# A change to a kernel

A Trainium2 kernel in raw Bass for eight cores. Each change is traced through the code before it is run; then its result is given, and at the end why.

## The inputs

From the reference program:

~~~python
kernel_name = 'mk_seq_postln_d1_jaxref_1024_f8151c'
def setup_inputs(seed: int = 0):
    np.random.seed(seed)
    _w = jnp.asarray
    def _L0_attn_setup():
        import jax, jax.numpy as jnp
        import numpy as np
        B, T = (4, 2048)
        D_MODEL = 1024
        N_HEADS = 8
        HEAD_DIM = 256
        KV_LRANK = 64
        def _orthogonalize_per_head(w):
            chunks = w.reshape(N_HEADS, HEAD_DIM, D_MODEL)
            def ns(m):
                A = m @ m.T
                Bm = 1.5 * jnp.eye(HEAD_DIM, dtype=m.dtype) - 0.5 * A
                return Bm @ m
            return jax.vmap(ns)(chunks).reshape(w.shape)
        key = jax.random.key(seed)
        ks = jax.random.split(key, 6)
        def lin(k, out_dim, in_dim):
            bound = 1.0 / np.sqrt(in_dim)
            return jax.random.uniform(k, (out_dim, in_dim), jnp.float32, -bound, bound)
        Wq = _orthogonalize_per_head(lin(ks[0], N_HEADS * HEAD_DIM, D_MODEL))
        return {'x': jax.random.normal(ks[1], (B, T, D_MODEL), jnp.float32), 'Wq': Wq, 'Wkv_down': lin(ks[2], KV_LRANK, D_MODEL), 'Wk_up': lin(ks[3], N_HEADS * HEAD_DIM, KV_LRANK), 'Wv_up': lin(ks[4], N_HEADS * HEAD_DIM, KV_LRANK), 'Wo': lin(ks[5], D_MODEL, N_HEADS * HEAD_DIM)}
    _L0_attn_in = _L0_attn_setup()
    def _L0_ffn_setup():
        import jax, jax.numpy as jnp
        import numpy as np
        LORA_DIM = 16
        LORA_TOKEN_INDEX = 1
        B, S, D, H = (4, 2048, 1024, 4096)
        key = jax.random.key(seed)
        ks = jax.random.split(key, 6)
        x = jax.random.normal(ks[0], (B, S, D), dtype=jnp.float32)
        W1 = jax.random.normal(ks[1], (H, D), dtype=jnp.float32) * 0.02
        b1 = jnp.zeros((H,), dtype=jnp.float32)
        W2 = jax.random.normal(ks[2], (D, H), dtype=jnp.float32) * 0.02
        b2 = jnp.zeros((D,), dtype=jnp.float32)
        scale = jnp.asarray(0.001, dtype=jnp.float32)
        return {'x': x, 'W1': W1, 'b1': b1, 'W2': W2, 'b2': b2, 'scale': scale}
    _L0_ffn_in = _L0_ffn_setup()
    _d = {
        "L0_attn_x": _L0_attn_in["x"],
        "L0_attn_Wq": _L0_attn_in["Wq"],
        "L0_attn_Wkv_down": _L0_attn_in["Wkv_down"],
        "L0_attn_Wk_up": _L0_attn_in["Wk_up"],
        "L0_attn_Wv_up": _L0_attn_in["Wv_up"],
        "L0_attn_Wo": _L0_attn_in["Wo"],
        "L0_ffn_W1": _L0_ffn_in["W1"],
        "L0_ffn_b1": _L0_ffn_in["b1"],
        "L0_ffn_W2": _L0_ffn_in["W2"],
        "L0_ffn_b2": _L0_ffn_in["b2"],
        "L0_ffn_scale": _L0_ffn_in["scale"],
    }
    _x0 = _d["L0_attn_x"]
    _d["L0_attn_x"] = jax.random.normal(jax.random.fold_in(jax.random.key(seed), 1), (8, 2048, 1024), dtype=_x0.dtype)
    del _x0
    return _d
~~~

## The kernel

This version passes the check below. Parts that the changes do not touch are left out, as marked.

~~~python
import numpy as np
import concourse.bass as bass
import concourse.mybir as mybir
from concourse.bass_utils import run_bass_kernel_spmd
F32 = mybir.dt.float32
F32R = mybir.dt.float32r
BF16 = mybir.dt.bfloat16
AF = mybir.ActivationFunctionType
ALU = mybir.AluOpType
AX = mybir.AxisListType
D, T, H, LR, FF = 1024, 2048, 8, 64, 4096
DC = D // 128
QBS = 512
NQB = T // QBS
KC = T // 128
HCN = FF // 128
LN_EPS = 1e-5
U_CLAMP = 80.0
AL = 64.0
NU = 256
NM = 2 * HCN
NT = 32
HS = 5
def ge(e, sem, v):
    if v > 0:
        e.wait_ge(sem, v)
def u_on_act(n):
    return n % 8 in (0, 2, 3, 5, 6)
N_ACT_U = [sum(u_on_act(i) for i in range(n + 1)) for n in range(NU)]
N_DVE_U = [sum(not u_on_act(i) for i in range(n + 1)) for n in range(NU)]
ZB0 = [(0, 0), (0, 1), (0, 2), (0, 3), (1, 0), (1, 1), (1, 2), (1, 3), (2, 0), (2, 1), (3, 0), (3, 1),
       (2, 2), (2, 3), (3, 2), (3, 3)]
ZB1 = [(tq, cp) for tq in range(4) for cp in range(4)]
def build_nc():
    nc = bass.Bass("TRN2", target_bir_lowering=False, detect_race_conditions=False)
    def din(name, shape):
        return nc.dram_tensor(name, shape, F32, kind="ExternalInput").ap()
    xT = din("xT", [NQB, 128, DC, QBS])
    xtok = din("xtok", [T, D])
    wq = din("wq", [4, 128, 4, D])
    wku = din("wku", [128, 16, 128])
    wvu = din("wvu", [128, 16, 128])
    wkv = din("wkv", [128, DC, LR])
    wo = din("wo", [4, 128, 4, D])
    w1 = din("w1", [HCN, 128, DC, 128])
    w2 = din("w2", [8, 2, 128, 4, 512])
    b1c = din("b1c", [128, HCN])
    b2r = din("b2r", [1, D])
    scl = din("scl", [1, 1])
    out = nc.dram_tensor("out", [T, D], F32, kind="ExternalOutput").ap()
    z1d = nc.dram_tensor("z1d", [T, D], F32, kind="Internal").ap()
    evd = nc.dram_tensor("evd", [4, 4, 256], F32, kind="Internal").ap()
    base = 16640
    def at(name, shape, dt, off):
        return nc.alloc_sbuf_tensor_at(name, shape, dt, offset=base + off)
    idn = at("idn", [128, 128], F32, 0)
    b1s = at("b1s", [128, HCN], F32, 512)
    oddc = at("oddc", [128, DC, 8], F32, 640)
    z1cols = at("z1cols", [128, DC, 16], F32, 896)
    e1b = at("e1b", [128, 2, 128], F32, 1408)
    masks = at("masks", [128, 2, 128], BF16, 1408)
    bst = at("bst", [128, 8, 2, 6], F32, 2432)
    mv = at("mv", [128, 8, 2], F32, 2816)
    rsd = at("rsd", [128, 8], F32, 2880)
# ... lines 65 to 70 left out
    QS = at("QS", [128, NQB, H, QBS], F32R, 3584)
    WQ = at("WQ", [128, 2, 4, D], F32, 3584)
    AT = at("AT", [128, 4, D], F32, 36352)
    WKU = at("WKU", [128, 16, 128], F32, 52736)
    ZM = at("ZM", [128, 2, DC, 2, 512], F32R, 3584)
    KST = at("KST", [128, T], F32R, 69120)
    KVT = at("KVT", [128, KC, 2, 192], F32R, 77312)
    AM = at("AM", [128, 2, DC, 512], F32R, 101888)
    XM = at("XM", [128, 12, 2, 512], F32R, 134656)
    XR = at("XR", [128, 4, 2, 512], F32, 183808)
    KVS = at("KVS", [64, 2, 512], F32, 200192)
    WKV = at("WKV", [128, DC, LR], F32, 204288)
    WKM = at("WKM", [128, 2, DC, LR], F32R, 206336)
    SQK = at("SQK", [128, 2, 512], BF16, 200192)
    SQ = at("SQ", [128, 2, 512], BF16, 210432)
    KTD = at("KTD", [128, 512], F32, 134656)
    ET = at("ET", [128, 4, 1024], F32, 101888)
    EV = at("EV", [128, 4, 1024], F32R, 101888)
    EU = at("EU", [128, 3, 1024], F32R, 118272)
    DT = at("DT", [128, 512], F32, 130560)
    U32 = at("U32", [128, 512], F32, 132608)
    UM = at("UM", [128, 4, 2, 512], F32R, 134656)
    BT = at("BT", [128, 4, 2, D], F32R, 151040)
    XT = at("XT", [128, 4, D], F32, 183808)
    WO = at("WO", [128, 4, D], F32, 183808)
    ZS0 = at("ZS0", [128, 4, D], F32, 183808)
    WVU = at("WVU", [128, 16, 128], F32, 200192)
    HM = at("HM", [128, HS, 2, 1024], F32R, 69120)
    ZS1 = at("ZS1", [128, 2, D], F32, 69120 + 2 * 8192)
    W1R = [at("W1R0", [128, DC, 128], F32, 200192), at("W1R1", [128, DC, 128], F32, 110080)]
    W1M = [at("W1M0", [128, 2, DC, 128], F32R, 204288), at("W1M1", [128, 2, DC, 128], F32R, 114176)]
    W2R = at("W2R", [128, 4, 512], F32, 122368)
    E2 = at("E2", [128, 2, 512], F32, 130560)
    W2M = [at("W2M0", [128, 4, 2, 512], F32R, 134656), at("W2M1", [128, 4, 2, 512], F32R, 183808)]
    ACC = at("ACC", [128, 8, D], F32, 151040)
    S = [nc.alloc_psum_tensor("S0", [128, 1024], F32), nc.alloc_psum_tensor("S1", [128, 1024], F32)]
    P4 = [nc.alloc_psum_tensor(f"P{i}", [128, 512], F32) for i in range(4)]
    PU = P4[0:3]
    PY = P4[3]
    def sem(name):
        return nc.alloc_semaphore(name)
    s_c0, s_c1, s_wvu, s_wo, s_xt = sem("s_c0"), sem("s_c1"), sem("s_wvu"), sem("s_wo"), sem("s_xt")
    s_wq = [sem(f"s_wq{i}") for i in range(2)]
    s_x = [sem(f"s_x{i}") for i in range(4)]
    s_zst, s_evd = sem("s_zst"), sem("s_evd")
    s_out = [sem(f"s_out_{i}") for i in range(8)]
    s_zs0 = [sem(f"s_zs0_{i}") for i in range(2)]
    s_zs1 = sem("s_zs1")
    s_w1 = [sem(f"s_w1_{i}") for i in range(2)]
    s_w2 = [sem(f"s_w2_{i}") for i in range(4)]
    s_e2 = [sem(f"s_e2_{i}") for i in range(2)]
    s_acc = sem("s_acc")
    s_b2 = [sem(f"s_b2_{i}") for i in range(8)]
    pe_at, pe_tr, pe_kv, pe_kn, pe_kt, pe_q, pe_qn = (sem("pe_at"), sem("pe_tr"), sem("pe_kv"), sem("pe_kn"),
                                                     sem("pe_kt"), sem("pe_q"), sem("pe_qn"))
    pe_S, pe_pv, pe_bt, pe_y, pe_z1, pe_zb = (sem("pe_S"), sem("pe_pv"), sem("pe_bt"), sem("pe_y"),
                                             sem("pe_z1"), sem("pe_zb"))
    pe_F, pe_t = sem("pe_F"), sem("pe_t")
    a_at, a_au, a_xa, a_kst, a_kvs, a_sqk, a_qa, a_sqq = (sem("a_at"), sem("a_au"), sem("a_xa"), sem("a_kst"),
                                                        sem("a_kvs"), sem("a_sqk"), sem("a_qa"), sem("a_sqq"))
    a_wk, a_kt = sem("a_wk"), sem("a_kt")
    a_exp, a_eu, a_den, a_ua, a_btu, a_rs = (sem("a_exp"), sem("a_eu"), sem("a_den"), sem("a_ua"), sem("a_btu"),
                                            sem("a_rs"))
    a_za, a_gelu, a_ha, a_w1u, a_w2u, a_r2 = (sem("a_za"), sem("a_gelu"), sem("a_ha"), sem("a_w1u"), sem("a_w2u"),
                                             sem("a_r2"))
    v_wk, v_av, v_xq, v_kst, v_km, v_qq, v_qm, v_kt, v_nb = (sem("v_wk"), sem("v_av"), sem("v_xq"), sem("v_kst"),
                                                          sem("v_km"), sem("v_qq"), sem("v_qm"), sem("v_kt"),
                                                          sem("v_nb"))
    v_eu, v_ev, v_rc, v_u32, v_uq, v_btv, v_r1, v_st, v_z, v_zc = (
        sem("v_eu"), sem("v_ev"), sem("v_rc"), sem("v_u32"), sem("v_uq"), sem("v_btv"), sem("v_r1"), sem("v_st"),
        sem("v_z"), sem("v_zc"))
    v_zq, v_w1f, v_w1v, v_w2f, v_w2v, v_hq, v_add, v_s2, v_n2 = (
        sem("v_zq"), sem("v_w1f"), sem("v_w1v"), sem("v_w2f"), sem("v_w2v"), sem("v_hq"), sem("v_add"),
        sem("v_s2"), sem("v_n2"))
    g_c, g_idn = sem("g_c"), sem("g_idn")
    def f(ap):
        return ap.bitcast(F32)
    def xslot(tb, c):
        return (tb * DC + c) % 12
    def z_out(tq, cp, m):
        h, r = tq // 2, (tq % 2) * 256
        return ZM[:, h, 2 * cp:2 * cp + 2, m, r:r + 256]
    def pv_head(n):
        return n // 8
    def hd(i):
        return PU[i % 3]
    def sync_program(e):
        e.dma_start(out=WKU[:], in_=wku).then_inc(s_c0, 16)
        e.dma_start(out=WKV[:], in_=wkv).then_inc(s_c0, 16)
        def load_wq(p):
            for j in range(4):
                e.dma_start(out=WQ[:, p % 2, j, :], in_=wq[p, :, j, :]).then_inc(s_wq[p % 2], 16)
        def load_x(k):
            tb, j = divmod(k, 4)
            ge(e, v_xq, 2 * (k - 4) + 2)
            e.dma_start(out=XR[:, k % 4, :, :], in_=xT[tb, :, 2 * j:2 * j + 2, :]).then_inc(s_x[k % 4], 16)
        load_wq(0)
        load_wq(1)
        e.dma_start(out=b1s[:], in_=b1c).then_inc(s_c1, 16)
        e.dma_start(out=sclc[:], in_=bass.AP(tensor=scl.tensor, offset=scl.offset,
                                             ap=[[0, 128], [1, 1]])).then_inc(s_c1, 16)
        e.wait_ge(pe_at, 1)
        load_wq(2)
        for k in range(4):
            load_x(k)
        e.wait_ge(pe_at, 2)
        load_wq(3)
        for k in range(4, 16):
            load_x(k)
        e.wait_ge(pe_q, 16)
        e.wait_ge(pe_kt, 4)
        e.dma_start(out=WVU[:], in_=wvu).then_inc(s_wvu, 16)
        for p in range(4):
            if p == 0:
                e.wait_ge(v_xq, 32)
            else:
                e.wait_ge(pe_bt, 2 * p)
            for j in range(4):
                e.dma_start(out=WO[:, j, :], in_=wo[p, :, j, :]).then_inc(s_wo, 16)
        def load_xt(qi):
            for t in range(4):
                r = (qi * 4 + t) * 128
                e.dma_start(out=XT[:, t, :], in_=xtok[r:r + 128, :]).then_inc(s_xt, 16)
        e.wait_ge(pe_bt, 8)
        load_xt(0)
        e.wait_ge(s_zst, 64)
        e.wait_ge(pe_z1, 1)
        load_xt(1)
        def load_w1(m):
            hc = m % HCN
            s = m % 2
            if m == 0:
                e.wait_ge(pe_bt, 8)
                e.wait_ge(s_zst, 64)
            elif m == 1:
                e.wait_ge(pe_pv, 255)
            else:
                e.wait_ge(v_w1v, m - 1)
            e.dma_start(out=W1R[s][:], in_=w1[hc]).then_inc(s_w1[s], 16)
            tok = 1 + 2 * (hc // 8)
            src = z1d[tok:tok + 1, (hc % 8) * 128:(hc % 8 + 1) * 128]
            e.dma_start(out=e1b[:, s, :], in_=bass.AP(tensor=src.tensor, offset=src.offset,
                                                      ap=[[0, 128], [1, 128]])).then_inc(s_w1[s], 16)
        def load_w2(tau):
            g, half = divmod(tau % 16, 2)
            for k in range(4):
                if tau == 0:
                    if k == 0:
                        e.wait_ge(pe_pv, NU)
                else:
                    e.wait_ge(v_w2v, 4 * (tau - 1) + k + 1)
                e.dma_start(out=W2R[:, k, :], in_=w2[g, half, :, k, :]).then_inc(s_w2[k], 16)
        def load_e2(tau):
            g, half = divmod(tau % 16, 2)
            if tau < 2:
                e.wait_ge(v_uq, 16)
            else:
                e.wait_ge(v_w2f, 8 * (tau - 1))
            if tau == 0:
                e.wait_ge(s_evd, 256)
            for ii in range(2):
                src = evd[2 * half + ii, g // 2, :]
                e.dma_start(out=E2[:, tau % 2, ii * 256:(ii + 1) * 256],
                            in_=bass.AP(tensor=src.tensor, offset=src.offset,
                                        ap=[[0, 128], [1, 256]])).then_inc(s_e2[tau % 2], 16)
        load_w1(0)
        e.wait_ge(s_zst, 128)
        load_xt(2)
        e.wait_ge(s_zst, 192)
        for t in range(8):
            if t >= 4:
                e.wait_ge(pe_zb, 4 * (t // 2 - 1))
            e.dma_start(out=ZS0[:, t % 4, :], in_=z1d[t * 128:(t + 1) * 128, :]).then_inc(s_zs0[(t // 2) % 2], 16)
        load_w1(1)
        load_w2(0)
        e.wait_ge(pe_zb, 16)
        load_xt(3)
        load_e2(0)
        load_e2(1)
        load_w1(2)
        load_w1(3)
        load_w2(1)
        load_w1(4)
        load_w1(5)
        load_e2(2)
        load_w2(2)
        load_w1(6)
        for G in range(15):
            load_w1(4 * G + 7)
            if G < 14 and G != 7:
                load_w1(4 * G + 8)
            load_e2(2 * G + 3)
            load_w2(2 * G + 3)
            if G == 7:
                load_w1(4 * G + 8)
            if G < 14:
                load_e2(2 * G + 4)
                load_w2(2 * G + 4)
                load_w1(4 * G + 9)
                load_w1(4 * G + 10)
        for t in range(8):
            e.wait_ge(s_out[t], 32)
        e.nop()
    def tensor_program(e):
        def at_pair(p):
            e.wait_ge(s_wq[p % 2], 64 * (p // 2 + 1))
            if p == 0:
                e.wait_ge(s_c0, 32)
            ge(e, a_at, p - 1)
            for half in range(2):
                for j in range(4):
                    mm = e.matmul(S[p % 2][:, half * 512:(half + 1) * 512], WKU[:, 4 * p + j, :],
                                  WQ[:, p % 2, j, half * 512:(half + 1) * 512], start=(j == 0), stop=(j == 3))
            mm.then_inc(pe_at)
        def tr_pair(p):
            e.wait_ge(a_at, p + 1)
            if p == 0:
                e.wait_ge(g_idn, 2)
            for half in range(2):
                b = 2 * p + half
                ge(e, v_av, b - 1)
                for j in range(4):
                    c = 4 * half + j
                    mm = e.transpose(PU[b % 2][:, j * 128:(j + 1) * 128], AT[:, p, c * 128:(c + 1) * 128], idn[:])
                mm.then_inc(pe_tr)
# ... lines 296 to 334 left out
        def qn(n):
            e.wait_ge(a_sqq, n + 1)
            ge(e, v_qm, n)
            e.matmul(S[0][:, 0:512], masks[:, 0, :], SQ[:, n % 2, :], start=True, stop=True)
            e.matmul(S[0][:, 512:1024], masks[:, 1, :], SQ[:, n % 2, :], start=True, stop=True).then_inc(pe_qn)
# ... lines 340 to 357 left out
        def scores(n):
            qi, h, kk = n // 64, (n // 8) % 8, n % 8
            if n == 0:
                e.wait_ge(v_qm, 16)
                e.wait_ge(v_kst, 4)
                e.wait_ge(a_kst, 4)
                e.wait_ge(v_qq, 32)
            if n == 1:
                e.wait_ge(v_kt, 4)
                e.wait_ge(a_kt, 2)
            ge(e, a_exp, n - 1)
            for j in range(2):
                k0 = (2 * kk + j) * 128
                mm = e.matmul(S[n % 2][:, j * 512:(j + 1) * 512], KST[:, k0:k0 + 128], QS[:, qi, h, :],
                              start=True, stop=True)
            mm.then_inc(pe_S)
        def weighted(n):
            hi, kk = pv_head(n), n % 8
            o = 64 if hi % 2 == 0 else 0
            e.wait_ge(v_ev, n + 1)
            if u_on_act(n):
                e.wait_ge(a_eu, N_ACT_U[n])
            if n == 0:
                e.wait_ge(g_c, 6)
                e.wait_ge(v_kt, 4)
                e.wait_ge(a_kt, 2)
            if kk == 0 and hi >= 3:
                e.wait_ge(v_u32, 2 * ((hi - 3) // 2 + 1))
            for j in range(2):
                kc = 2 * kk + j
                e.matmul(hd(hi)[:], KVT[:, kc, 0, o:o + 128], EU[:, n % 3, j * 512:(j + 1) * 512],
                         start=(kc == 0), stop=False)
                mm = e.matmul(hd(hi)[:], KVT[:, kc, 1, o:o + 128], EV[:, n % 4, j * 512:(j + 1) * 512],
                              start=False, stop=(kc == KC - 1))
            mm.then_inc(pe_pv)
        def bt_half(p, half):
            i = 2 * p + half
            e.wait_ge(s_wo, 64 * (p + 1))
            if i == 0:
                e.wait_ge(s_wvu, 16)
            ge(e, v_btv, i)
            for j in range(4):
                mm = e.matmul(PY[:], WVU[:, 4 * p + j, :], WO[:, j, half * 512:(half + 1) * 512],
                              start=(j == 0), stop=(j == 3))
            mm.then_inc(pe_bt)
        def y_half(qi, j):
            t, half = divmod(j, 2)
            i = 8 * qi + j
            if j == 0:
                e.wait_ge(a_ua, 4 * (qi + 1))
                e.wait_ge(v_uq, 4 * (qi + 1))
                if qi == 0:
                    e.wait_ge(v_btv, 8)
                if qi == 2:
                    e.wait_ge(v_zc, 1)
                if qi == 3:
                    e.wait_ge(v_zq, 16)
            ge(e, v_r1, i)
            for p in range(4):
                e.matmul(PY[:], UM[:, p, 0, t * 128:(t + 1) * 128], BT[:, p, 0, half * 512:(half + 1) * 512],
                         start=(p == 0), stop=False)
                mm = e.matmul(PY[:], UM[:, p, 1, t * 128:(t + 1) * 128], BT[:, p, 1, half * 512:(half + 1) * 512],
                              start=False, stop=(p == 3))
            mm.then_inc(pe_y)
        def z1_cols():
            e.wait_ge(v_z, 1)
            e.wait_ge(v_r1, 8)
            for c in range(DC):
                mm = e.transpose(PY[:, c * 32:(c + 1) * 32], XT[0:32, 0, c * 128:(c + 1) * 128], idn[0:32, 0:32])
            mm.then_inc(pe_z1)
        def zb(b, j):
            i = 16 * b + j
            if b == 0:
                tq, cp = ZB0[j]
                bank = PY[:]
                if j == 0:
                    e.wait_ge(v_r1, 24)
                ge(e, v_zq, i)
                ge(e, a_za, i)
                if cp == 0:
                    e.wait_ge(s_zs0[tq % 2], 32 * (tq // 2 + 1))
                src = [ZS0[:, (2 * tq) % 4, :], ZS0[:, (2 * tq + 1) % 4, :]]
            else:
                tq, cp = ZB1[j]
                bank = S[(j // 2) % 2][:, (j % 2) * 512:(j % 2 + 1) * 512]
                if j < 4:
                    e.wait_ge(v_hq, HCN)
                    e.wait_ge(a_ha, HCN)
                else:
                    e.wait_ge(v_zq, i - 3)
                if cp == 0:
                    e.wait_ge(s_zs1, 32 * (tq + 1))
                src = [ZS1[:, 0, :], ZS1[:, 1, :]]
            for cc in range(2):
                for tt in range(2):
                    c = 2 * cp + cc
                    o = cc * 256 + tt * 128
                    mm = e.transpose(bank[:, o:o + 128], src[tt][:, c * 128:(c + 1) * 128], idn[:])
            mm.then_inc(pe_zb)
        def ffn1(m):
            b = m // HCN
            if m % HCN == 0:
                e.wait_ge(v_zq, 16 * (b + 1))
            e.wait_ge(v_w1v, m + 1)
            e.wait_ge(a_w1u, m + 1)
            if m >= 2:
                e.wait_ge(v_hq, m - 1)
                e.wait_ge(a_ha, m - 1)
            ps = S[m % 2]
            for c in range(DC):
                for k in range(2):
                    for half in range(2):
                        mm = e.matmul(ps[:, half * 512:(half + 1) * 512], W1M[m % 2][:, k, c, :],
                                      ZM[:, half, c, k, :], start=(c == 0 and k == 0),
                                      stop=(c == DC - 1 and k == 1))
            mm.then_inc(pe_F)
        def ffn2(tau, t):
            i = 8 * tau + t
            G = tau // 2
# ... lines 477 to 481 left out
            if i < 4:
                e.wait_ge(v_r1, 32)
                e.wait_ge(v_u32, 32)
            else:
                e.wait_ge(v_add, i - 3)
            ps = P4[i % 4]
            for k in range(4):
                hs = (4 * G + k) % HS
                e.matmul(ps[:], HM[:, hs, 0, t * 128:(t + 1) * 128], W2M[tau % 2][:, k, 0, :],
                         start=(k == 0), stop=False)
                mm = e.matmul(ps[:], HM[:, hs, 1, t * 128:(t + 1) * 128], W2M[tau % 2][:, k, 1, :],
                              start=False, stop=(k == 3))
            mm.then_inc(pe_t)
        scores(0)
        scores(1)
        for n in range(NU + 1):
            qi, u = divmod(n, 64)
            if n + 2 < NU:
                scores(n + 2)
            if n >= 1:
                weighted(n - 1)
            if qi == 0 and u >= 10 and (u - 10) % 12 in (0, 2) and u < 50:
                bt_half((u - 10) // 12, ((u - 10) % 12) // 2)
            if 1 <= qi <= 3 and 8 <= u <= 22 and u % 2 == 0:
                y_half(qi - 1, (u - 8) // 2)
            if qi == 1 and u == 32:
                z1_cols()
            if qi == 3 and 36 <= u <= 58 and u % 2 == 0:
                zb(0, (u - 36) // 2)
        for j in range(12, 16):
            zb(0, j)
        ffn1(0)
        ffn1(1)
        for j in range(8):
            y_half(3, j)
        ffn1(2)
        ffn1(3)
        for G in range(16):
            if G not in (7, 15):
                ffn1(4 * G + 4)
            for t in range(8):
                ffn2(2 * G, t)
                if G == 7 and t in (0, 1, 4, 5):
                    j = 4 * (t // 4) + 2 * (t % 4)
                    zb(1, j)
                    zb(1, j + 1)
            for t in range(8):
                ffn2(2 * G + 1, t)
                if G == 7 and t in (0, 1, 4, 5):
                    j = 8 + 4 * (t // 4) + 2 * (t % 4)
                    zb(1, j)
                    zb(1, j + 1)
            if G == 7:
                ffn1(32)
# ... lines 536 to 539 left out
    def vector_program(e):
        def stt_q(o, a, x):
            return e.scalar_tensor_tensor(o, f(a), -(AL - 1.0), x, op0=ALU.mult, op1=ALU.add)
        def stt_v(o, w, u):
            return e.scalar_tensor_tensor(o, w, AL, f(u), op0=ALU.mult, op1=ALU.subtract)
        def av(b):
            p, half = divmod(b, 2)
            e.wait_ge(a_au, b + 1)
            cs = slice(4 * half, 4 * half + 4)
            pc = slice(p * 128, (p + 1) * 128)
            stt_v(AM[:, 1, cs, pc], PU[b % 2][:].rearrange("p (a b) -> p a b", a=4),
                  AM[:, 0, cs, pc]).then_inc(v_av)
        def xq(tb, c):
            i = tb * DC + c
            e.wait_ge(a_xa, i + 1)
            s = xslot(tb, c)
            stt_q(XM[:, s, 1, :], XM[:, s, 0, :], XR[:, (i // 2) % 4, i % 2, :]).then_inc(v_xq)
        def kst_v(tb):
            e.wait_ge(a_sqk, tb + 1)
            ts = slice(tb * 512, (tb + 1) * 512)
            stt_v(KST[64:128, ts], PY[0:64, :], KST[0:64, ts]).then_inc(v_kst)
        def km(tb):
            e.wait_ge(pe_kn, tb + 1)
            e.reduce_max(kmx[:, tb:tb + 1], PU[2][:], axis=AX.X).then_inc(v_km)
        def kt(i):
# ... lines 565 to 570 left out
            ge(e, v_kt, 2 * i)
            e.tensor_sub(td, src, f(ka)).then_inc(v_kt)
            e.wait_ge(v_kt, 2 * i + 1)
            e.scalar_tensor_tensor(KVT[:, 8 * i:8 * i + 8, 1, 64:128], td, AL - 1.0, src,
                                   op0=ALU.mult, op1=ALU.add).then_inc(v_kt)
        def q_evac(n):
            tb, p = divmod(n, 4)
            e.wait_ge(a_sqq, n + 1)
            stt_q(QS[64:128, tb, 2 * p, :], QS[0:64, tb, 2 * p, :], PU[n % 2][0:64, :]).then_inc(v_qq)
            stt_q(QS[64:128, tb, 2 * p + 1, :], QS[0:64, tb, 2 * p + 1, :], PU[n % 2][64:128, :]).then_inc(v_qq)
        def qm(n):
            tb, p = divmod(n, 4)
            e.wait_ge(pe_qn, n + 1)
            e.reduce_max(qmx[:, 8 * tb + 2 * p:8 * tb + 2 * p + 2],
                         S[0][:].rearrange("p (a b) -> p a b", a=2), axis=AX.X).then_inc(v_qm)
# ... lines 586 to 594 left out
        for tb in range(NQB):
            kst_v(tb)
            for p in range(4):
                n = 4 * tb + p
                q_evac(n)
                if tb < 3 and p in (1, 3):
                    for c in range(4 if p == 3 else 0, 8 if p == 3 else 4):
                        xq(tb + 1, c)
                if p == 0:
# ... lines 604 to 614 left out
        e.wait_ge(v_nb, 2)
        e.tensor_scalar(nbias[:], nbias[:], U_CLAMP, -1.0, op0=ALU.min, op1=ALU.mult).then_inc(v_nb)
        def unit(n):
            x = ET[:, n % 4, :]
            if not u_on_act(n):
                e.wait_ge(a_exp, n + 1)
                ge(e, pe_pv, n - 2)
                e.tensor_scalar_mul(EU[:, n % 3, :], x, (AL - 1.0) / AL).then_inc(v_eu)
                e.wait_ge(v_eu, N_DVE_U[n])
            else:
                e.wait_ge(a_eu, N_ACT_U[n])
            e.tensor_sub(EV[:, n % 4, :], x, f(EU[:, n % 3, :])).then_inc(v_ev)
        def recip(P, k):
            if k == 0:
                e.wait_ge(a_den, 2 * P + 2)
            cs = slice(k * 128, (k + 1) * 128)
            e.reciprocal(DT[:, cs], DT[:, cs]).then_inc(v_rc)
        def u32(P):
            e.wait_ge(v_rc, 4 * P + 4)
            ge(e, a_ua, P)
            ge(e, v_uq, P)
            for h in range(2):
                ps = slice(h * 64, h * 64 + 64)
                e.tensor_mul(U32[ps, :], hd(2 * P + h)[ps, :], DT[ps, :]).then_inc(v_u32)
        def uq(P):
            e.wait_ge(a_ua, P + 1)
            stt_q(UM[:, P % 4, 1, :], UM[:, P % 4, 0, :], U32[:]).then_inc(v_uq)
        def epilogue(P, k):
            if 2 <= k <= 5:
                recip(P, k - 2)
            if k == 5:
                u32(P)
            if k == (8 if P % 4 == 0 else 6):
                uq(P)
        def btv(i):
            p, half = divmod(i, 2)
            e.wait_ge(a_btu, i + 1)
            hs = slice(half * 512, (half + 1) * 512)
            stt_v(BT[:, p, 1, hs], PY[:], BT[:, p, 0, hs]).then_inc(v_btv)
        def r1(qi, j):
            t, half = divmod(j, 2)
            i = 8 * qi + j
            hs = slice(half * 512, (half + 1) * 512)
            e.wait_ge(pe_y, i + 1)
            e.wait_ge(s_xt, 64 * (qi + 1))
            e.tensor_add(XT[:, t, hs], PY[:], XT[:, t, hs]).then_inc(v_r1)
            e.wait_ge(v_r1, i + 1)
            e.bn_stats(bst[:, t, half, :], XT[:, t, hs]).then_inc(v_st)
            if half == 1:
                e.wait_ge(v_st, 13 * qi + 3 * t + 2)
                e.bn_aggr(mv[:, t, :], bst[:, t, :, :]).then_inc(v_st)
        def var_eps(qi):
            e.wait_ge(v_st, 13 * qi + 12)
            e.tensor_scalar_add(rsd[:, 0:4], mv[:, 0:4, 1], LN_EPS).then_inc(v_st)
        def z_norm(qi, t):
            e.wait_ge(a_rs, 2 * (qi + 1))
            e.tensor_scalar(XT[:, t, :], XT[:, t, :], mv[:, t, 0:1], lnv[:, t:t + 1],
                            op0=ALU.subtract, op1=ALU.mult).then_inc(v_z)
        def z_cols():
            e.wait_ge(pe_z1, 1)
            e.wait_ge(s_c1, 32)
            e.tensor_scalar(oddc[:], PY[:, 0:256].rearrange("p (c t) -> p c t", c=8)[:, :, 2:18:2],
                            sclc[:], None, op0=ALU.mult).then_inc(v_zc)
        def zq(i):
            b, j = divmod(i, 16)
            tq, cp = (ZB0 if b == 0 else ZB1)[j]
            bank = PY[:] if b == 0 else S[(j // 2) % 2][:, (j % 2) * 512:(j % 2 + 1) * 512]
            e.wait_ge(a_za, i + 1)
            stt_q(z_out(tq, cp, 1), z_out(tq, cp, 0), bank.rearrange("p (a b) -> p a b", a=2)).then_inc(v_zq)
        def w1_fold(m):
            hc, s = m % HCN, m % 2
            e.wait_ge(s_w1[s], 32 * (m // 2 + 1))
            if m == 0:
                e.wait_ge(v_zc, 1)
            for c in range(DC):
                fold = e.scalar_tensor_tensor(W1R[s][:, c, :], e1b[:, s, :],
                                              oddc[:, c, hc // 8:hc // 8 + 1], W1R[s][:, c, :],
                                              op0=ALU.mult, op1=ALU.add)
            fold.then_inc(v_w1f)
        def w1_v(m):
            s = m % 2
            e.wait_ge(a_w1u, m + 1)
            stt_v(W1M[s][:, 1, :, :], W1R[s][:], W1M[s][:, 0, :, :]).then_inc(v_w1v)
        def w2_fold(tau, k):
# ... lines 699 to 703 left out
            for ii in range(2):
                cs = slice(ii * 256, (ii + 1) * 256)
                j = 4 + 2 * half + ii
                e.scalar_tensor_tensor(W2R[:, k, cs], E2[:, tau % 2, cs], oddc[:, hc % 8, j:j + 1],
                                       W2R[:, k, cs], op0=ALU.mult, op1=ALU.add).then_inc(v_w2f)
        def w2_v(tau, k):
            e.wait_ge(a_w2u, 4 * tau + k + 1)
            stt_v(W2M[tau % 2][:, k, 1, :], W2R[:, k, :], W2M[tau % 2][:, k, 0, :]).then_inc(v_w2v)
        def w2_prep(tau):
            w2_fold(tau, 0)
            w2_fold(tau, 1)
            w2_v(tau, 0)
            w2_fold(tau, 2)
            w2_v(tau, 1)
            w2_fold(tau, 3)
            w2_v(tau, 2)
            w2_v(tau, 3)
        def hq(m):
            s = m % HS
            e.wait_ge(a_ha, m + 1)
            stt_q(HM[:, s, 1, :], HM[:, s, 0, :], S[m % 2][:]).then_inc(v_hq)
        def add(tau, t):
            i = 8 * tau + t
            b, half = tau // 16, tau % 2
            hs = slice(half * 512, (half + 1) * 512)
            e.wait_ge(pe_t, i + 1)
            if tau % 16 < 2 and half == 0:
                e.wait_ge(s_b2[t], 16 * (b + 1))
            e.tensor_add(ACC[:, t, hs], P4[i % 4][:], ACC[:, t, hs]).then_inc(v_add)
        def stats2(b, t):
            e.wait_ge(v_add, 8 * (16 * b + 15) + t + 1)
            for half in range(2):
                e.bn_stats(bst[:, t, half, :], ACC[:, t, half * 512:(half + 1) * 512]).then_inc(v_s2)
            e.wait_ge(v_s2, 32 * b + 4 * t + 2)
            e.bn_aggr(mv[:, t, :], bst[:, t, :, :]).then_inc(v_s2)
            e.wait_ge(v_s2, 32 * b + 4 * t + 3)
            e.tensor_scalar_add(rsd[:, t:t + 1], mv[:, t, 1:2], LN_EPS).then_inc(v_s2)
        def norm2(b, t):
            e.wait_ge(a_r2, 2 if b == 0 else 2 + 2 * (t + 1))
            e.tensor_scalar(ACC[:, t, :], ACC[:, t, :], mv[:, t, 0:1], lnv[:, t:t + 1],
                            op0=ALU.subtract, op1=ALU.mult).then_inc(v_n2)
        e.wait_ge(v_nb, 3)
        for n in range(NU):
            qi, u = divmod(n, 64)
            unit(n)
            if n >= 16:
                epilogue(n // 16 - 1, n % 16)
            if qi == 0 and u >= 11 and (u - 11) % 12 in (0, 2) and u < 51:
                btv(2 * ((u - 11) // 12) + ((u - 11) % 12) // 2)
            if qi >= 1 and 9 <= u <= 23 and u % 2 == 1:
                r1(qi - 1, (u - 9) // 2)
            if qi >= 1 and u == 24:
                var_eps(qi - 1)
            if qi >= 1 and 27 <= u <= 30:
                z_norm(qi - 1, u - 27)
            if qi == 1 and u == 33:
                z_cols()
            if qi == 3 and u == 31:
                w1_fold(0)
            if qi == 3 and u == 33:
                w1_v(0)
            if qi == 3 and 37 <= u <= 59 and u % 2 == 1:
                zq((u - 37) // 2)
        for i in range(12, 16):
            zq(i)
        for k in range(2, 6):
            epilogue(15, k)
        w1_fold(1)
        epilogue(15, 6)
        w1_v(1)
        hq(0)
        w1_fold(2)
        for j in range(2):
            r1(3, j)
        w1_v(2)
        for j in range(2, 5):
            r1(3, j)
        hq(1)
        w1_fold(3)
        for j in range(5, 8):
            r1(3, j)
        w1_v(3)
        var_eps(3)
        w2_prep(0)
        for t in range(4):
            z_norm(3, t)
        hq(2)
        w1_fold(4)
# ... lines 792 to 867 left out
    def scalar_program(e):
        def scaled(o, x, s):
            return e.activation(out=o, in_=x, func=AF.Copy, scale=s)
        def at_copy(p):
            e.wait_ge(pe_at, p + 1)
            scaled(AT[:, p, :], S[p % 2][:], 1.0 / 16.0).then_inc(a_at)
        def au(b):
            p, half = divmod(b, 2)
            e.wait_ge(pe_tr, b + 1)
            scaled(AM[:, 0, 4 * half:4 * half + 4, p * 128:(p + 1) * 128],
                   PU[b % 2][:].rearrange("p (a b) -> p a b", a=4), AL - 1.0).then_inc(a_au)
        def xa(tb, c):
            i = tb * DC + c
            k = i // 2
            if i % 2 == 0:
                e.wait_ge(s_x[k % 4], 16 * (k // 4 + 1))
            if i >= 12:
                ptb = (i - 12) // DC
                e.wait_ge(pe_q, 4 * (ptb + 1))
            scaled(XM[:, xslot(tb, c), 0, :], XR[:, k % 4, i % 2, :], 1.0 / AL).then_inc(a_xa)
        def kv_evac(tb):
            e.wait_ge(pe_kv, tb + 1)
            scaled(KST[0:64, tb * 512:(tb + 1) * 512], PY[0:64, :], AL - 1.0).then_inc(a_kst)
            ge(e, pe_kt, tb - 1)
            scaled(KVS[:, tb % 2, :], PY[0:64, :], 1.0).then_inc(a_kvs)
            ge(e, pe_kn, tb - 1)
            e.activation(out=SQK[64:128, tb % 2, :], in_=PY[0:64, :], func=AF.Square).then_inc(a_sqk)
        def q_evac(n):
            tb, p = divmod(n, 4)
            e.wait_ge(pe_q, n + 1)
            if n == 0:
                e.wait_ge(pe_tr, 8)
            scaled(QS[0:64, tb, 2 * p, :], PU[n % 2][0:64, :], 1.0 / AL).then_inc(a_qa)
            scaled(QS[0:64, tb, 2 * p + 1, :], PU[n % 2][64:128, :], 1.0 / AL).then_inc(a_qa)
            ge(e, pe_qn, n - 1)
            e.activation(out=SQ[:, n % 2, :], in_=PU[n % 2][:], func=AF.Square).then_inc(a_sqq)
        def kt_a(i):
            e.wait_ge(pe_kt, 2 * i + 2)
            if i == 0:
                e.wait_ge(g_c, 6)
            scaled(KVT[:, 8 * i:8 * i + 8, 0, 64:128],
                   S[1][:, i * 512:(i + 1) * 512].rearrange("p (a b) -> p a b", a=8), 1.0).then_inc(a_kt)
        e.wait_ge(s_c0, 32)
        scaled(WKM[:, 0, :, :], WKV[:], AL - 1.0).then_inc(a_wk)
        at_copy(0)
        at_copy(1)
# ... lines 914 to 923 left out
        for tb in range(NQB):
            kv_evac(tb)
            for p in range(4):
                q_evac(4 * tb + p)
                if tb < 3 and p in (1, 3):
                    for c in range(4 if p == 3 else 0, 8 if p == 3 else 4):
                        xa(tb + 1, c)
        kt_a(0)
        kt_a(1)
        def exp(n):
            qi, h = n // 64, (n // 8) % 8
            e.wait_ge(pe_S, n + 1)
            ge(e, pe_pv, n - 3)
            if n == 0:
                e.wait_ge(v_nb, 3)
            e.activation(out=ET[:, n % 4, :], in_=S[n % 2][:], func=AF.Exp,
                         bias=nbias[:, 8 * qi + h:8 * qi + h + 1], scale=1.0).then_inc(a_exp)
        def eu(n):
            e.wait_ge(a_exp, n + 1)
            ge(e, pe_pv, n - 2)
            scaled(EU[:, n % 3, :], ET[:, n % 4, :], (AL - 1.0) / AL).then_inc(a_eu)
        def den(P, h):
            ge(e, v_u32, 2 * P)
            e.wait_ge(pe_pv, 16 * P + 8 * (h + 1))
            src = hd(2 * P + h)[64:128, :] if h == 0 else hd(2 * P + h)[0:64, :]
            scaled(DT[h * 64:h * 64 + 64, :], src, 1.0).then_inc(a_den)
        def ua(P):
            e.wait_ge(v_u32, 2 * P + 2)
            ge(e, pe_y, 8 * (P // 4))
            scaled(UM[:, P % 4, 0, :], U32[:], 1.0 / AL).then_inc(a_ua)
        def btu(i):
            p, half = divmod(i, 2)
            e.wait_ge(pe_bt, i + 1)
            scaled(BT[:, p, 0, half * 512:(half + 1) * 512], PY[:], AL - 1.0).then_inc(a_btu)
        def rstd(qi):
            e.wait_ge(v_st, 13 * qi + 13)
            e.activation(out=rsd[:, 4:8], in_=rsd[:, 0:4], func=AF.Ln).then_inc(a_rs)
            e.wait_ge(a_rs, 2 * qi + 1)
            ge(e, v_z, 4 * qi)
            e.activation(out=lnv[:, 0:4], in_=rsd[:, 4:8], func=AF.Exp, scale=-0.5).then_inc(a_rs)
        def za(i):
            b, j = divmod(i, 16)
            tq, cp = (ZB0 if b == 0 else ZB1)[j]
            bank = PY[:] if b == 0 else S[(j // 2) % 2][:, (j % 2) * 512:(j % 2 + 1) * 512]
            e.wait_ge(pe_zb, i + 1)
            if i == 0:
                e.wait_ge(pe_S, 192)
            if i == 12:
                e.wait_ge(pe_S, NU)
            if i == 16:
                e.wait_ge(pe_F, HCN)
            scaled(z_out(tq, cp, 0), bank.rearrange("p (a b) -> p a b", a=2), 1.0 / AL).then_inc(a_za)
        def gelu_h(m):
            b, hc, s = m // HCN, m % HCN, m % HS
            ps = S[m % 2]
            e.wait_ge(pe_F, m + 1)
            e.activation(out=ps[:], in_=ps[:], func=AF.Gelu, bias=b1s[:, hc:hc + 1]).then_inc(a_gelu)
            e.wait_ge(a_gelu, m + 1)
            if m >= HS:
                e.wait_ge(pe_t, 16 * ((m - HS) // 4 + 1))
            if m == 32:
                e.wait_ge(pe_zb, 32)
            scaled(HM[:, s, 0, :], ps[:], 1.0 / AL).then_inc(a_ha)
        def w1_u(m):
            s = m % 2
            e.wait_ge(v_w1f, m + 1)
            if m == 1:
                e.wait_ge(pe_pv, NU)
            ge(e, pe_F, m - 1)
            scaled(W1M[s][:, 0, :, :], W1R[s][:], AL - 1.0).then_inc(a_w1u)
        def w2_u(tau, k):
            e.wait_ge(v_w2f, 8 * tau + 2 * k + 2)
            if tau == 0:
                e.wait_ge(pe_y, 32)
            elif tau == 1:
                e.wait_ge(s_zst, 256)
            else:
                e.wait_ge(pe_t, 8 * (tau - 1))
            scaled(W2M[tau % 2][:, k, 0, :], W2R[:, k, :], AL - 1.0).then_inc(a_w2u)
        exp(0)
        for n in range(NU):
            qi, u = divmod(n, 64)
            if n + 1 < NU:
                exp(n + 1)
            if u_on_act(n):
                eu(n)
            P, k = n // 16, n % 16
            if k == 10:
                den(P, 0)
            if P >= 1 and k == 1:
                den(P - 1, 1)
            if P >= 1 and k == (8 if (P - 1) % 4 == 0 else 6):
                ua(P - 1)
            if qi == 0 and u >= 11 and (u - 11) % 12 in (0, 2) and u < 51:
                btu(2 * ((u - 11) // 12) + ((u - 11) % 12) // 2)
            if qi >= 1 and u == 25:
                rstd(qi - 1)
            if qi == 3 and u == 32:
                w1_u(0)
            if qi == 3 and 37 <= u <= 59 and u % 2 == 1:
                za((u - 37) // 2)
        for i in range(12, 16):
            za(i)
        den(15, 1)
        w1_u(1)
        ua(15)
        gelu_h(0)
        w1_u(2)
        gelu_h(1)
        w1_u(3)
        rstd(3)
        for k in range(4):
            w2_u(0, k)
# ... lines 1037 to 1085 left out
    def gpsimd_program(e):
# ... lines 1087 to 1103 left out
        for qi in range(NQB):
            for t in range(4):
                e.wait_ge(v_z, 4 * qi + t + 1)
                r = (qi * 4 + t) * 128
                e.dma_start(out=z1d[r:r + 128, :], in_=XT[:, t, :]).then_inc(s_zst, 16)
            if qi == 0:
                e.wait_ge(s_zst, 64)
                for i in range(4):
                    for r in range(4):
# ... lines 1113 to 1126 left out
        def store_out(b):
            for t in range(8):
                e.wait_ge(v_n2, 8 * b + t + 1)
                r = (8 * b + t) * 128
                e.dma_start(out=out[r:r + 128, :], in_=ACC[:, t, :]).then_inc(s_out[t], 16)
# ... lines 1132 to 1151 left out
_NC_CACHE = None
def kernel(L0_attn_x, L0_attn_Wq, L0_attn_Wkv_down, L0_attn_Wk_up, L0_attn_Wv_up,
           L0_attn_Wo, L0_ffn_W1, L0_ffn_b1, L0_ffn_W2, L0_ffn_b2, L0_ffn_scale):
    global _NC_CACHE
    def arr(a):
        return np.asarray(a, dtype=np.float32)
    def padded(wu):
        o = np.zeros((128, 16, 128), np.float32)
        w = arr(wu).reshape(16, 128, LR)
        for fc in range(16):
            k = ((fc // 2) % 2) * 64
            o[:, fc, k:k + 64] = w[fc]
        return o
    x = arr(L0_attn_x)
    B = x.shape[0]
# ... lines 1167 to 1178 left out
    if _NC_CACHE is None:
        _NC_CACHE = build_nc()
# ... lines 1181 to 1188 left out
~~~

## The check

Each version is built for the chip and then run in the instruction-level simulator with its race detector on. The run must end, and the outputs must be finite and agree with the reference within bounds. A version can fail by a data race, a semaphore race, a deadlock, NaN or inf, wrong values, a read of memory that it has not written, or a refusal by the build. The simulator fills memory that was never written with NaN and refuses most reads of bytes that still belong to an earlier tile.

## Change 1, to the kernel above

~~~diff
--- before.py
+++ after.py
@@ -24,8 +24,11 @@
 def ge(e, sem, v):
     if v > 0:
         e.wait_ge(sem, v)
+BT_U = {10: 0, 12: 1, 22: 2, 24: 3, 36: 4, 38: 5, 50: 6, 52: 7}
 def u_on_act(n):
-    return n % 8 in (0, 2, 3, 5, 6)
+    if n >= 64 and 10 <= n % 64 < 36:
+        return n % 4 != 3
+    return n % 2 == 0
 N_ACT_U = [sum(u_on_act(i) for i in range(n + 1)) for n in range(NU)]
 N_DVE_U = [sum(not u_on_act(i) for i in range(n + 1)) for n in range(NU)]
 ZB0 = [(0, 0), (0, 1), (0, 2), (0, 3), (1, 0), (1, 1), (1, 2), (1, 3), (2, 0), (2, 1), (3, 0), (3, 1),
@@ -49,6 +52,8 @@
     scl = din("scl", [1, 1])
     out = nc.dram_tensor("out", [T, D], F32, kind="ExternalOutput").ap()
     z1d = nc.dram_tensor("z1d", [T, D], F32, kind="Internal").ap()
+    dnd = nc.dram_tensor("dnd", [2, 2, 512], F32, kind="Internal").ap()
+    rcd = nc.dram_tensor("rcd", [2, 2, 512], F32, kind="Internal").ap()
     evd = nc.dram_tensor("evd", [4, 4, 256], F32, kind="Internal").ap()
     base = 16640
     def at(name, shape, dt, off):
@@ -95,6 +100,7 @@
     WO = at("WO", [128, 4, D], F32, 183808)
     ZS0 = at("ZS0", [128, 4, D], F32, 183808)
     WVU = at("WVU", [128, 16, 128], F32, 200192)
+    RC = at("RC", [128, 8], F32, 3328)
     HM = at("HM", [128, HS, 2, 1024], F32R, 69120)
     ZS1 = at("ZS1", [128, 2, D], F32, 69120 + 2 * 8192)
     W1R = [at("W1R0", [128, DC, 128], F32, 200192), at("W1R1", [128, DC, 128], F32, 110080)]
@@ -120,6 +126,7 @@
     s_w2 = [sem(f"s_w2_{i}") for i in range(4)]
     s_e2 = [sem(f"s_e2_{i}") for i in range(2)]
     s_acc = sem("s_acc")
+    s_dn, s_di, s_ro, s_ri = sem("s_dn"), sem("s_di"), sem("s_ro"), sem("s_ri")
     s_b2 = [sem(f"s_b2_{i}") for i in range(8)]
     pe_at, pe_tr, pe_kv, pe_kn, pe_kt, pe_q, pe_qn = (sem("pe_at"), sem("pe_tr"), sem("pe_kv"), sem("pe_kn"),
                                                      sem("pe_kt"), sem("pe_q"), sem("pe_qn"))
@@ -180,22 +187,41 @@
         e.wait_ge(pe_q, 16)
         e.wait_ge(pe_kt, 4)
         e.dma_start(out=WVU[:], in_=wvu).then_inc(s_wvu, 16)
-        for p in range(4):
+        def load_wo(p):
             if p == 0:
                 e.wait_ge(v_xq, 32)
             else:
                 e.wait_ge(pe_bt, 2 * p)
             for j in range(4):
                 e.dma_start(out=WO[:, j, :], in_=wo[p, :, j, :]).then_inc(s_wo, 16)
+        def den_in(P):
+            for h in range(2):
+                e.wait_ge(a_den, 2 * P + h + 1)
+                r = 64 if h == 0 else 0
+                e.dma_start(out=dnd[P % 2, h:h + 1, :], in_=DT[r:r + 1, :]).then_inc(s_dn, 16)
+            e.wait_ge(s_dn, 32 * (P + 1))
+            src = dnd[P % 2, 0:1, 0:1]
+            e.dma_start(out=RC[:], in_=bass.AP(tensor=src.tensor, offset=src.offset,
+                                               ap=[[8, 128], [1, 8]])).then_inc(s_di, 16)
+        def den_out(P):
+            e.wait_ge(v_rc, P + 1)
+            dst = rcd[P % 2, 0:1, 0:1]
+            e.dma_start(out=bass.AP(tensor=dst.tensor, offset=dst.offset, ap=[[8, 128], [1, 8]]),
+                        in_=RC[:]).then_inc(s_ro, 16)
+            e.wait_ge(s_ro, 16 * (P + 1))
+            ge(e, v_u32, 2 * P)
+            for h in range(2):
+                src = rcd[P % 2, h:h + 1, :]
+                e.dma_start(out=DT[h * 64:h * 64 + 64, :],
+                            in_=bass.AP(tensor=src.tensor, offset=src.offset,
+                                        ap=[[0, 64], [1, 512]])).then_inc(s_ri, 16)
+        def den_trip(P):
+            den_in(P)
+            den_out(P)
         def load_xt(qi):
             for t in range(4):
                 r = (qi * 4 + t) * 128
                 e.dma_start(out=XT[:, t, :], in_=xtok[r:r + 128, :]).then_inc(s_xt, 16)
-        e.wait_ge(pe_bt, 8)
-        load_xt(0)
-        e.wait_ge(s_zst, 64)
-        e.wait_ge(pe_z1, 1)
-        load_xt(1)
         def load_w1(m):
             hc = m % HCN
             s = m % 2
@@ -233,16 +259,41 @@
                 e.dma_start(out=E2[:, tau % 2, ii * 256:(ii + 1) * 256],
                             in_=bass.AP(tensor=src.tensor, offset=src.offset,
                                         ap=[[0, 128], [1, 256]])).then_inc(s_e2[tau % 2], 16)
-        load_w1(0)
-        e.wait_ge(s_zst, 128)
-        load_xt(2)
-        e.wait_ge(s_zst, 192)
-        for t in range(8):
+        def load_zs0(t):
             if t >= 4:
                 e.wait_ge(pe_zb, 4 * (t // 2 - 1))
             e.dma_start(out=ZS0[:, t % 4, :], in_=z1d[t * 128:(t + 1) * 128, :]).then_inc(s_zs0[(t // 2) % 2], 16)
+        load_wo(0)
+        load_wo(1)
+        den_trip(0)
+        load_wo(2)
+        den_trip(1)
+        load_wo(3)
+        den_trip(2)
+        e.wait_ge(pe_bt, 8)
+        load_xt(0)
+        for P in range(3, 6):
+            den_trip(P)
+        e.wait_ge(s_zst, 64)
+        e.wait_ge(pe_z1, 1)
+        load_xt(1)
+        load_w1(0)
+        for P in range(6, 10):
+            den_trip(P)
+        e.wait_ge(s_zst, 128)
+        load_xt(2)
+        for P in range(10, 14):
+            den_trip(P)
+        e.wait_ge(s_zst, 192)
+        for t in range(6):
+            load_zs0(t)
+        den_trip(14)
+        load_zs0(6)
+        load_zs0(7)
         load_w1(1)
+        den_in(15)
         load_w2(0)
+        den_out(15)
         e.wait_ge(pe_zb, 16)
         load_xt(3)
         load_e2(0)
@@ -382,7 +433,7 @@
                 e.wait_ge(v_kt, 4)
                 e.wait_ge(a_kt, 2)
             if kk == 0 and hi >= 3:
-                e.wait_ge(v_u32, 2 * ((hi - 3) // 2 + 1))
+                e.wait_ge(v_u32, hi - 2)
             for j in range(2):
                 kc = 2 * kk + j
                 e.matmul(hd(hi)[:], KVT[:, kc, 0, o:o + 128], EU[:, n % 3, j * 512:(j + 1) * 512],
@@ -500,14 +551,14 @@
                 scores(n + 2)
             if n >= 1:
                 weighted(n - 1)
-            if qi == 0 and u >= 10 and (u - 10) % 12 in (0, 2) and u < 50:
-                bt_half((u - 10) // 12, ((u - 10) % 12) // 2)
-            if 1 <= qi <= 3 and 8 <= u <= 22 and u % 2 == 0:
-                y_half(qi - 1, (u - 8) // 2)
-            if qi == 1 and u == 32:
+            if qi == 0 and u in BT_U:
+                bt_half(BT_U[u] // 2, BT_U[u] % 2)
+            if 1 <= qi <= 3 and 12 <= u <= 26 and u % 2 == 0:
+                y_half(qi - 1, (u - 12) // 2)
+            if qi == 1 and u == 36:
                 z1_cols()
-            if qi == 3 and 36 <= u <= 58 and u % 2 == 0:
-                zb(0, (u - 36) // 2)
+            if qi == 3 and 40 <= u <= 62 and u % 2 == 0:
+                zb(0, (u - 40) // 2)
         for j in range(12, 16):
             zb(0, j)
         ffn1(0)
@@ -624,27 +675,27 @@
             else:
                 e.wait_ge(a_eu, N_ACT_U[n])
             e.tensor_sub(EV[:, n % 4, :], x, f(EU[:, n % 3, :])).then_inc(v_ev)
-        def recip(P, k):
-            if k == 0:
-                e.wait_ge(a_den, 2 * P + 2)
-            cs = slice(k * 128, (k + 1) * 128)
-            e.reciprocal(DT[:, cs], DT[:, cs]).then_inc(v_rc)
-        def u32(P):
-            e.wait_ge(v_rc, 4 * P + 4)
-            ge(e, a_ua, P)
-            ge(e, v_uq, P)
-            for h in range(2):
-                ps = slice(h * 64, h * 64 + 64)
-                e.tensor_mul(U32[ps, :], hd(2 * P + h)[ps, :], DT[ps, :]).then_inc(v_u32)
+        def recip(P):
+            e.wait_ge(s_di, 16 * (P + 1))
+            e.reciprocal(RC[:], RC[:]).then_inc(v_rc)
+        def u32(P, h):
+            if h == 0:
+                e.wait_ge(s_ri, 32 * (P + 1))
+                ge(e, a_ua, P)
+                ge(e, v_uq, P)
+            ps = slice(h * 64, h * 64 + 64)
+            e.tensor_mul(U32[ps, :], hd(2 * P + h)[ps, :], DT[ps, :]).then_inc(v_u32)
         def uq(P):
             e.wait_ge(a_ua, P + 1)
             stt_q(UM[:, P % 4, 1, :], UM[:, P % 4, 0, :], U32[:]).then_inc(v_uq)
         def epilogue(P, k):
-            if 2 <= k <= 5:
-                recip(P, k - 2)
-            if k == 5:
-                u32(P)
-            if k == (8 if P % 4 == 0 else 6):
+            if k == 4:
+                recip(P)
+            if k == 7:
+                u32(P, 0)
+            if k == 8:
+                u32(P, 1)
+            if k == (13 if P % 4 == 0 else 10):
                 uq(P)
         def btv(i):
             p, half = divmod(i, 2)
@@ -748,28 +799,29 @@
             unit(n)
             if n >= 16:
                 epilogue(n // 16 - 1, n % 16)
-            if qi == 0 and u >= 11 and (u - 11) % 12 in (0, 2) and u < 51:
-                btv(2 * ((u - 11) // 12) + ((u - 11) % 12) // 2)
-            if qi >= 1 and 9 <= u <= 23 and u % 2 == 1:
-                r1(qi - 1, (u - 9) // 2)
-            if qi >= 1 and u == 24:
+            if qi == 0 and u - 1 in BT_U:
+                btv(BT_U[u - 1])
+            if qi >= 1 and 13 <= u <= 27 and u % 2 == 1:
+                r1(qi - 1, (u - 13) // 2)
+            if qi >= 1 and u == 28:
                 var_eps(qi - 1)
-            if qi >= 1 and 27 <= u <= 30:
-                z_norm(qi - 1, u - 27)
-            if qi == 1 and u == 33:
+            if qi >= 1 and 31 <= u <= 34:
+                z_norm(qi - 1, u - 31)
+            if qi == 1 and u == 37:
                 z_cols()
             if qi == 3 and u == 31:
                 w1_fold(0)
             if qi == 3 and u == 33:
                 w1_v(0)
-            if qi == 3 and 37 <= u <= 59 and u % 2 == 1:
-                zq((u - 37) // 2)
+            if qi == 3 and 41 <= u <= 63 and u % 2 == 1:
+                zq((u - 41) // 2)
         for i in range(12, 16):
             zq(i)
-        for k in range(2, 6):
-            epilogue(15, k)
+        recip(15)
         w1_fold(1)
-        epilogue(15, 6)
+        u32(15, 0)
+        u32(15, 1)
+        uq(15)
         w1_v(1)
         hq(0)
         w1_fold(2)
@@ -945,8 +997,8 @@
         def den(P, h):
             ge(e, v_u32, 2 * P)
             e.wait_ge(pe_pv, 16 * P + 8 * (h + 1))
-            src = hd(2 * P + h)[64:128, :] if h == 0 else hd(2 * P + h)[0:64, :]
-            scaled(DT[h * 64:h * 64 + 64, :], src, 1.0).then_inc(a_den)
+            r = 64 if h == 0 else 0
+            scaled(DT[r:r + 1, :], hd(2 * P + h)[r:r + 1, :], 1.0).then_inc(a_den)
         def ua(P):
             e.wait_ge(v_u32, 2 * P + 2)
             ge(e, pe_y, 8 * (P // 4))
@@ -1012,16 +1064,16 @@
                 den(P, 0)
             if P >= 1 and k == 1:
                 den(P - 1, 1)
-            if P >= 1 and k == (8 if (P - 1) % 4 == 0 else 6):
+            if P >= 1 and k == (12 if (P - 1) % 4 == 0 else 9):
                 ua(P - 1)
-            if qi == 0 and u >= 11 and (u - 11) % 12 in (0, 2) and u < 51:
-                btu(2 * ((u - 11) // 12) + ((u - 11) % 12) // 2)
-            if qi >= 1 and u == 25:
+            if qi == 0 and u - 1 in BT_U:
+                btu(BT_U[u - 1])
+            if qi >= 1 and u == 29:
                 rstd(qi - 1)
             if qi == 3 and u == 32:
                 w1_u(0)
-            if qi == 3 and 37 <= u <= 59 and u % 2 == 1:
-                za((u - 37) // 2)
+            if qi == 3 and 41 <= u <= 63 and u % 2 == 1:
+                za((u - 41) // 2)
         for i in range(12, 16):
             za(i)
         den(15, 1)
~~~

### Trace

1. The diff, hunk by hunk.
 - `BT_U` is new, and `u_on_act` is rewritten; `N_ACT_U` and `N_DVE_U` follow from it.
 - New DRAM tensors `dnd` and `rcd`, each [2,2,512]; new SBUF `RC` [128,8] at 3328 (32 bytes); new semaphores `s_dn`, `s_di`, `s_ro`, `s_ri`.
 - Sync queue: `load_wo`, `den_in`, `den_out` and `load_zs0` become functions, and the order is rewritten around 16 round trips.
 - PE: the bank wait of `weighted` becomes `hi - 2`; `bt_half`, `y_half`, `z1_cols` and `zb` move to later units.
 - DVE: `recip` works on `RC`, `u32` splits by head, and the epilogue, `r1`, `var_eps`, `z_norm`, `z_cols` and `zq` move.
 - ACT: `den` copies one row, and `ua`, `btu`, `rstd` and `za` move.

2. New split of units. Can an EU, EV or ET slot be overwritten early? `EU[:, n % 3, :]` is written by either engine after `ge(e, pe_pv, n - 2)`, so weighted(n-3) is complete. `EV[:, n % 4, :]` follows the same wait, directly on DVE or through `a_eu`. exp(n) waits `pe_pv, n - 3`, so weighted(n-4) is done; that needed `v_ev` n-3, after both reads of that ET slot. The counts come from the same function on all engines: n=0 gives N_ACT_U 1, n=1 gives N_DVE_U 1, n=75 is DVE and n=77 is ACT. Nothing depends on the old pattern.

3. Rows of `den`. For even heads `o = 64`, so output rows 0-63 hold values and 64-127 the sums, consistent with the old `hd(...)[64:128, :]` read. The new code copies row 64 to `DT[64:65]`; for odd heads, row 0 to row 0. One row suffices if all 64 sum rows are equal. The old code gave each value row its own sum row; the KVT fill lies in left-out gpsimd lines, but the sum half cannot differ per row in a softmax denominator. `den_in` uses the same `r`, and `u32` uses rows h*64 onward for both head and DT. The rows match.

4. The trip's layout. `dnd[P % 2]` is 1024 contiguous floats: row h starts at 512h. `[[8,128],[1,8]]` spreads all 1024 over RC, and the reverse pattern stores them to `rcd`. `[[0,64],[1,512]]` at row h broadcasts into DT rows 64h to 64h+63. Each destination element is named once; only the source repeats, which the Trainium skill allows. All elements of RC, dnd, rcd and DT are written before reading. Operands are SBUF or DRAM for DMA, and the PSUM row is read by ACT at partition 0 or 64.

5. Order inside a trip, P=0: `a_den` 1 and 2, two stores, `s_dn` 32, load RC, `s_di` 16, DVE reciprocal, `v_rc` 1, store, `s_ro` 16, two loads, `s_ri` 32, `u32`. P=15: 32, 512, 256, 16, 256, 512. Could the two DMAs sharing `s_dn` or `s_ri` make a wait ambiguous? Each wait is for the full sum of all issued so far. The next pair on `s_dn` is issued after `s_dn` passed; the next on `s_ri` after `ge(e, v_u32, 2 * P)`, whose u32 waited for the earlier total. The Trainium skill says the full increment means the data has landed, and DRAM write-then-read is gated that way here.

6. Reuse of DT and RC. den(P,h) waits `v_u32` 2P, so u32(P-1) has finished with DT. den_out(P) writes DT after `s_dn`, so both row reads are over. RC is reloaded after `s_ro` of the previous trip. U32 is rewritten after `a_ua` P and `v_uq` P, at h=0, which precedes h=1 on DVE.

7. PSUM reuse. Head hi takes the bank of head hi-3, read by u32 number hi-2. hi=3 waits 1, hi=4 waits 2, hi=31 waits 29. Could `den` still be reading? u32 comes after the trip that needed both dens. Does den(P,0) meet u32 in a bank? It waits for u32(P-1) entirely.

8. Deadlock in the steady loop. Weighted(16P+8) needs u32(P-1,0) on DVE at n=16P+7; that unit needs only pe_pv up to 16P+5. Weighted(16P+16) needs u32(P-1,1), at 16P+8. ACT den(P,0) at 16P+10 needs the same unit, and den(P-1,1) at 16P+1 needs pe_pv 16P, available from PE iteration 16P. recip(P-1) sits at DVE 16P+4, after ACT 16P+1. `ua` at ACT k=9 follows u32 at k=8; `uq` at k=10 follows it. For P%4==0 they are at 12 and 13: ua(4qi) at u=28 needs pe_y 8qi, whose last y_half is at u=26, needing r1 at u=25. y_half at u=12 needs uq at u=10. No cycle.

9. Sync queue, with waits between trips.
 - `load_wo(1)` needs pe_bt 2 (PE 12); trip 0 ends near DVE 20; `load_wo(2)` needs PE 24 and serves PE 36; trip 1 needs recip at DVE 36; `load_wo(3)` needs pe_bt 6 at PE 38 and serves PE 50; recip(2) is at DVE 52.
 - load_xt(0) needs PE 52, and r1 uses it at n=77. Trip 5 ends near DVE 100; s_zst 64 follows z_norm at 95-98; pe_z1 is at PE 100; trip 6 starts with ACT 106.
 - Trip 9 ends near DVE 164; s_zst 128 follows z_norm at 159-162; load_xt(2) serves n=205.
 - Trip 13 ends near 228; s_zst 192 follows 223-226; zb starts at PE 232. load_zs0(4) needs pe_zb 4 at PE 238, before recip(14) at DVE 244. load_zs0(6) needs pe_zb 8 at PE 246; tile tq=3 is used at PE 252. Does PE 246 need trip 14 finished? Its weighted(245) is not a new head; weighted(248) at PE 249 needs u32(14,0), already issued. This closes.

10. The tail. load_w1(1) waits pe_pv 255; den_in(15) needs den(15,1) after za(12..15), which PE and DVE complete without sync. load_w2(0) waits pe_pv 256 only at k=0. recip(15) precedes w1_fold(1), whose load is already issued; den_out(15) needs only v_rc 16 and v_u32 30. ACT does w1_u(1) then ua(15); DVE does u32, then uq, then w1_v(1). No cycle. E2 overlaps DT and U32, but load_e2 waits `v_uq` 16.

11. Moved units. BT_U has 8 entries; btu and btv sit at u+1, and PE waits `v_btv` i. r1 ends at 27, var_eps 28, rstd 29, z_norm 31-34, z1_cols 36, z_cols 37. zb runs u=40..62 with za and zq at 41..63: 12 trips, then 12..15 outside as before. PY passes in turn by `v_r1`, `v_uq` (its 8 comes after z_cols on DVE) and `v_zq`. za(0) still waits pe_S 192 and za(12) pe_S 256, so live QS is kept.

12. RC's address. Its bytes 3328-3360 lie below QS at 3584 and above rsd's end at 2912. The small tensors of lines 65 to 70 are left out, so disjointness cannot be confirmed; known needs such as qmx and nbias (32 floats each), lnv (8), kmx and sclc come to about 310 bytes and can end before 3328. Other users of `v_rc` in left-out lines are likewise unseen. Four more semaphores on roughly 110 stay below the 256 on the core, of which some are reserved.

13. Weighing. No printed line gives a failure. The riskiest new access is the broadcast into DT, closed by `e.wait_ge(s_dn, 32 * (P + 1))` and `ge(e, v_u32, 2 * P)` before it and `e.wait_ge(s_ri, 32 * (P + 1))` after. The residue is RC's unseen neighbours. The forecast is a pass.

Verdict before the run: it passes the check (chance of passing: 83 in 100).

### Result

The version passed the check. It also gave the right result on a Trainium2 chip.

## Why change 1 passed

A near version failed with a data race:

~~~text
RaceCondition: Single-core race (core 0)
WRITE(W1M0_91) without proper synchronization with prior op READ(DN_85) that updates s_dn to 432, but this WRITE only waited on s_dn >= 416. The prior op is SDMA packets on HWDGE queue of SP (qSPDynamicHW) engines 0 (#145 on engine 0).
Prior Instruction I-350 :  SP DMACopy out=[dt.float32@dnd_set+1024:[[512, 1], [1, 512]]] in=[dt.float32@DN_85_set+32768:[[512, 1], [1, 512]]] queue=qSPDynamicHW mode=Copy oob_is_err=True cce_op=AluOpType.bypass single_packet=False ant_dge_precooked=True  update:S[s_dn]+=16
[cut]
~~~

From that version to this one:

~~~diff
--- before.py
+++ after.py
@@ -101,6 +101,5 @@
     ZS0 = at("ZS0", [128, 4, D], F32, 183808)
     WVU = at("WVU", [128, 16, 128], F32, 200192)
-    DN = at("DN", [128, 512], F32, 208384)
-    RC = at("RC", [128, 8], F32, 210432)
+    RC = at("RC", [128, 8], F32, 3328)
     HM = at("HM", [128, HS, 2, 1024], F32R, 69120)
     ZS1 = at("ZS1", [128, 2, D], F32, 69120 + 2 * 8192)
@@ -200,5 +199,5 @@
                 e.wait_ge(a_den, 2 * P + h + 1)
                 r = 64 if h == 0 else 0
-                e.dma_start(out=dnd[P % 2, h:h + 1, :], in_=DN[r:r + 1, :]).then_inc(s_dn, 16)
+                e.dma_start(out=dnd[P % 2, h:h + 1, :], in_=DT[r:r + 1, :]).then_inc(s_dn, 16)
             e.wait_ge(s_dn, 32 * (P + 1))
             src = dnd[P % 2, 0:1, 0:1]
@@ -997,9 +996,8 @@
             scaled(EU[:, n % 3, :], ET[:, n % 4, :], (AL - 1.0) / AL).then_inc(a_eu)
         def den(P, h):
-            if P >= 1:
-                e.wait_ge(s_dn, 32 * P)
+            ge(e, v_u32, 2 * P)
             e.wait_ge(pe_pv, 16 * P + 8 * (h + 1))
             r = 64 if h == 0 else 0
-            scaled(DN[r:r + 1, :], hd(2 * P + h)[r:r + 1, :], 1.0).then_inc(a_den)
+            scaled(DT[r:r + 1, :], hd(2 * P + h)[r:r + 1, :], 1.0).then_inc(a_den)
         def ua(P):
             e.wait_ge(v_u32, 2 * P + 2)
~~~

The easiest thing to break is the staging memory for the denominator, because bytes here have successive owners.

The near version put `DN` at 208384, just past `WVU` (200192 plus 8192 bytes). `W1M0` starts at 204288 and also takes 8192 bytes, so its half `[:, 1]` begins exactly at 208384. The near `RC` at 210432 lay in that half too.

The message's read has source offset 32768 = 64 × 512 and raises `s_dn` to 432 = 27 × 16, so it is the h=0 store of P=13. The write had only 416 = 32 × 13 behind it, the count that the near `den(13, 0)` waited for. That write is likely `w1_v(0)` at n=225: nothing printed makes it wait for that store.

The passing version reads `DT[r:r + 1, :]` instead, at 130560. `ge(e, v_u32, 2 * P)` in `den` keeps the copy behind the previous `u32`. `e.wait_ge(s_dn, 32 * (P + 1))` keeps the broadcast behind both row stores, and `e.wait_ge(s_ri, 32 * (P + 1))` precedes `u32`. The later owner, `E2`, waits `v_uq` 16.

The deciding rule comes from the message: a write must be ordered after the completion of a DMA read of the same bytes. The Trainium skill adds that the full semaphore increment marks completion.

The trace in hindsight. Steps 6 and 10 decide it: they close the reuse of `DT` by `den`, the broadcast and `E2`. Step 10 has one false phrase, "needs only v_rc 16 and v_u32 30": `den_out(15)` also waits `s_ro` 256, raised by its own store, so the absence of a cycle stands. The other counts recompute correctly, including the P=15 totals 512, 256, 16, 256, 512 in step 5.

Step 12 rested on the left-out lines 65 to 70 and a guess of about 310 bytes. The pass shows no conflict on `RC` at 3328 in the checked run, but does not print the layout. Step 3 leaned on an unseen fill of `KVT`; the right values support equal sum rows. The trace did not test the new staging against `W1M0`.

To carry over. When a change adds an SBUF staging buffer at a fixed offset and a DMA reads it, compare its byte range with every later tenant's full extent, and find the wait on that DMA's completed count before the tenant's first write.
